# A change to a kernel

A Trainium2 kernel in raw Bass. Each change is traced through the code before it is run; then its result is given, and at the end why.

## The inputs

From the reference program:

~~~python
kernel_name = 'mk_macaron_d1_jaxref_r4_3b79d4'
_drawn_inputs = setup_inputs
def setup_inputs(seed: int=0):
    np.random.seed(seed)
    _w = jnp.asarray
    def _L0_attn_setup():
        import jax, jax.numpy as jnp
        import numpy as np
        from jax import lax
        B, T, HID, NH = (4, 512, 256, 16)
        D = HID // NH
        LN_EPS = 1e-05
        NORM_EPS = 1e-06
        key = jax.random.key(seed)
        ks = jax.random.split(key, 3)
        s = 0.02
        return {'x': jax.random.normal(ks[0], (B, T, HID), jnp.float32), 'ln_g': jnp.ones((HID,), jnp.float32), 'ln_b': jnp.zeros((HID,), jnp.float32), 'w_qkvb': jax.random.normal(ks[1], (HID, 4 * HID), jnp.float32) * s, 'b_qkvb': jnp.zeros((4 * HID,), jnp.float32), 'w_out': jax.random.normal(ks[2], (HID, HID), jnp.float32) * s, 'b_out': jnp.zeros((HID,), jnp.float32)}
    _L0_attn_in = _L0_attn_setup()
    def _L0_ffn_setup():
        import jax, jax.numpy as jnp
        import numpy as np
        D_IN, D_HID = (256, 1024)
        def _ternary(key, shape):
            return jax.random.randint(key, shape, -1, 2).astype(jnp.float32)
        def _tlin(x, w, s):
            return jnp.einsum('bsi,oi->bso', x, w) * s
        key = jax.random.key(seed)
        ks = jax.random.split(key, 12)
        inv = lambda fan: 1.0 / np.sqrt(fan).astype(np.float32)
        return {'x': jax.random.normal(ks[0], (4, 512, D_IN), dtype=jnp.float32), 'w1_w': _ternary(ks[1], (D_HID, D_IN)), 'w1_s': jax.random.uniform(ks[2], (D_HID,), dtype=jnp.float32) * inv(D_IN), 'w2_w': _ternary(ks[3], (D_HID, D_IN)), 'w2_s': jax.random.uniform(ks[4], (D_HID,), dtype=jnp.float32) * inv(D_IN), 'h1_w': _ternary(ks[5], (D_HID, D_HID)), 'h1_s': jax.random.uniform(ks[6], (D_HID,), dtype=jnp.float32) * inv(D_HID), 'h2_w': _ternary(ks[7], (D_HID, D_HID)), 'h2_s': jax.random.uniform(ks[8], (D_HID,), dtype=jnp.float32) * inv(D_HID), 'w3_w': _ternary(ks[9], (D_IN, D_HID)), 'w3_s': jax.random.uniform(ks[10], (D_IN,), dtype=jnp.float32) * inv(D_HID)}
    _L0_ffn_in = _L0_ffn_setup()
    _d = {'L0_attn_x': _L0_attn_in['x'], 'L0_attn_ln_g': _L0_attn_in['ln_g'], 'L0_attn_ln_b': _L0_attn_in['ln_b'], 'L0_attn_w_qkvb': _L0_attn_in['w_qkvb'], 'L0_attn_b_qkvb': _L0_attn_in['b_qkvb'], 'L0_attn_w_out': _L0_attn_in['w_out'], 'L0_attn_b_out': _L0_attn_in['b_out'], 'L0_ffn_w1_w': _L0_ffn_in['w1_w'], 'L0_ffn_w1_s': _L0_ffn_in['w1_s'], 'L0_ffn_w2_w': _L0_ffn_in['w2_w'], 'L0_ffn_w2_s': _L0_ffn_in['w2_s'], 'L0_ffn_h1_w': _L0_ffn_in['h1_w'], 'L0_ffn_h1_s': _L0_ffn_in['h1_s'], 'L0_ffn_h2_w': _L0_ffn_in['h2_w'], 'L0_ffn_h2_s': _L0_ffn_in['h2_s'], 'L0_ffn_w3_w': _L0_ffn_in['w3_w'], 'L0_ffn_w3_s': _L0_ffn_in['w3_s']}
    _x0 = _d['L0_attn_x']
    _d['L0_attn_x'] = jax.random.normal(jax.random.fold_in(jax.random.key(seed), 1), (4, 1024, 256), dtype=_x0.dtype)
    del _x0
    return _d
def setup_inputs(seed=0):
    import zlib
    import numpy as np
    out = dict(_drawn_inputs(seed))
    spreads = {'L0_attn_ln_g': (1.0, 0.2),
     'L0_attn_ln_b': (0.0, 0.1),
     'L0_attn_b_qkvb': (0.0, 0.1),
     'L0_attn_b_out': (0.0, 0.1)}
    factors = {}
    for name, (base, spread) in spreads.items():
        noise = np.random.default_rng([zlib.crc32(name.encode()), seed]).standard_normal(out[name].shape)
        drawn = base * np.exp(spread * noise) if base else spread * noise
        out[name] = jnp.asarray(drawn.astype(out[name].dtype))
    for name, factor in factors.items():
        out[name] = (out[name] * factor).astype(out[name].dtype)
    return out
~~~

## The kernel

This version passes the check below. Parts that the changes do not touch are left out, as marked.

~~~python
from contextlib import ExitStack
import concourse.bass as bass
from concourse import mybir
F32 = mybir.dt.float32
F16 = mybir.dt.float16
ALU = mybir.AluOpType
ACT = mybir.ActivationFunctionType
AX = mybir.AxisListType
P = 128
B, T, HID = 4, 1024, 256
NH, D = 16, 16
FF = 1024
LN_EPS = 1e-5
NORM_EPS = 1e-6
KT_IN = HID // P
KT_FF = FF // P
SLAB_T = 128
SLABS = T // SLAB_T
N = B * SLAB_T
C = 16
CH = SLAB_T // C
HP = P // D
QUADS = P // 32
GB = KT_IN * B
GP = GB // 2
ITEMS = GP * CH
RUNS = 2 * ITEMS
COLS = KT_IN * N
HALVES = 2
HCH = CH // HALVES
HRUNS = RUNS // HALVES
RING = 4
PAR = {}
for _name, _n in (("w1_s", KT_FF), ("w2_s", KT_FF), ("h1_s", KT_FF), ("h2_s", KT_FF), ("w3_s", KT_IN),
                  ("ln_g", KT_IN), ("ln_b", KT_IN), ("b_qkvb", 4 * KT_IN), ("b_out", KT_IN)):
    PAR[_name] = (sum(n for _, n in PAR.values()), _n)
NPAR = sum(n for _, n in PAR.values())
W_AT = {}
for _name, _n in (("w1", KT_IN * FF), ("w2", KT_IN * FF), ("h1", KT_FF * FF), ("h2", KT_FF * FF), ("w3", KT_FF * HID)):
    W_AT[_name] = (sum(n for _, n in W_AT.values()), _n)
W_COLS = sum(n for _, n in W_AT.values())
# ... lines 42 to 44 left out
W_DONE = {name: -(-(at + n) // W_PIECE) for name, (at, n) in W_AT.items()}
KK = [(t, t) for t in range(1, C)]
QK = [(t, t + 1) for t in range(C)]
KK_AT = [HRUNS * t * (t - 1) // 2 for t in range(C + 1)]
DOTS = HALVES * (len(KK) + len(QK))
DOT_KK = [h * len(KK) for h in range(HALVES)]
DOT_QK = [HALVES * len(KK) + h * len(QK) for h in range(HALVES)]
SPLITS = DOT_QK[1] - DOT_KK[1]
PAIR_BUFFERS, HALF_BUFFERS = 4, 3
L2, L3, LO = 2 * KT_FF, 2 * KT_FF + 4 * KT_FF, 2 * KT_FF + 8 * KT_FF
SLOTS = LO + KT_FF
FFN_BANKS = 4
FFN_S, FFN_V = 4 * KT_FF, KT_IN
FFN_U = FFN_S + FFN_V
# ... lines 59 to 73 stand in the diff
E_PROJ = [2, 3, 4, 5, 8, 9, 10, 11]
E_NORM, E_KROOT = 7, 10
E_RETR = [14] + [29 + 16 * c for c in range(CH - 1)]
E_STATE = [E_RETR[0] + 13] + [e + 14 for e in E_RETR[1:]]
E_OUT = 160
LN_B = dict(sum=11, mean=12, square=15, sq_sum=16, var=19, root=25, apply=45, low=47)
LN_NEXT = dict(sum=50, mean=53, square=61, sq_sum=62, var=65, root=109, apply=125, low=127)
LN_ATT = dict(sum=129, mean=131, square=142, sq_sum=143, var=146, root=164, apply=168, y_root=172, low=174)
LN_ATT_FIRST = dict(sum=-18, mean=-15, square=-13, sq_sum=-11, var=-9, root=-4, apply=-2, y_root=4, low=8)
LN_LAST = dict(sum=0, mean=2, square=4, sq_sum=5, var=6, root=8, apply=13, low=13)
LN_SECOND = dict(sum=46, mean=48, square=50, sq_sum=51, var=54, root=60, apply=70, y_root=75, low=80)
QUARTERS = 4
SOLVE_B = {8: "offset", 9: 0, 10: 1, 11: 2, 12: 3}
BESIDE_B = {(1, "d"): "norm"}
# ... lines 88 to 90 left out
BOTH, ONE_FIRST, ONE_LAST = (TICKS, 0, 1, 1), (SLOTS, -18, 20, 18), (SLOTS, 0, 1, 17)
def ticks_of(slot, kind):
    slots, start, head_slots, head_ticks = kind
    def upto(x):
        if x <= head_slots:
            return start + x * head_ticks // head_slots
        rest = TICKS - start - head_ticks
        return start + head_ticks + (x - head_slots) * rest // (slots - head_slots)
    return range(upto(slot), upto(slot + 1))
def is_zero(v):
    return isinstance(v, int) and v == 0
def reads(who, j):
    return ATT_USES[:j + 1].count(who)
def dots_beside(c):
    if 1 <= c < HCH:
        return range(DOT_KK[1] + 5 * (c - 1), DOT_KK[1] + 5 * c)
    if c >= HCH:
        return range(DOT_QK[0] + 4 * (c - HCH), DOT_QK[0] + 4 * (c - HCH) + 4)
    return range(0)
TAKE_STEPS = range(6, C, 2)
PAIR_LEAD = {False: 4, True: 6}
HIGH_LEAD, LOW_LEAD = 4, 3
DOT_TICK = {DOT_KK[0] + i: E_RETR[0] + 2 + 2 * i // 3 for i in range(len(KK))}
# ... lines 114 to 119 stand in the diff
    return [q for q, e in DOT_TICK.items() if e == tick and split in (None, is_split(q))]
def dot(q):
    if q < DOT_QK[0]:
        h, j = divmod(q, len(KK))
        return (False, h) + KK[j]
    h, j = divmod(q - DOT_QK[0], len(QK))
    return (True, h) + QK[j]
def build(nc, x, w, wqkvb, wout, par, out):
    with ExitStack() as ctx:
        def sb(name, shape, dt=F32):
            return ctx.enter_context(nc.sbuf_tensor(name, shape, dt))
        def bank(name):
            return ctx.enter_context(nc.psum_tensor(name, [P, 512], F32))
        def sem(name):
            return ctx.enter_context(nc.semaphore(name))
# ... lines 135 to 145 left out
        quad_ones = sb("quad_ones", [P, QUADS])
        side_ones = sb("side_ones", [P, 2])
        X = sb("X", [P, RING, KT_IN, N])
# ... lines 149 to 157 left out
        hid_lo = [sb(f"hid_lo{i}", [P, KT_FF, N], F16) for i in range(2)]
        KQ = sb("KQ", [P, 2, COLS])
        V = sb("V", [P, COLS])
        beta = sb("beta", [P, COLS])
        U = sb("U", [P, COLS])
        O = sb("O", [P, COLS])
        k_sq = O
        O_in = sb("O_in", [P, COLS])
        k_raw = O_in
        NK = sb("NK", [P, HALVES, KK_AT[C]])
        stage = NK[:, :, :].rearrange("p h n -> p (h n)")
        pairs = sb("pairs", [P, PAIR_BUFFERS, N])
        pairs_hi = sb("pairs_hi", [P, HALF_BUFFERS, N], F16)
        pairs_lo = sb("pairs_lo", [P, HALF_BUFFERS, N], F16)
# ... lines 172 to 193 stand in the diff
        ffn_filled, ffn_read, ffn_added = sem("ffn_filled"), sem("ffn_read"), sem("ffn_added")
        hid_mixed, hid_hi_ready, hid_lo_ready = sem("hid_mixed"), sem("hid_hi_ready"), sem("hid_lo_ready")
        att_filled, att_read_v, att_read_s = sem("att_filled"), sem("att_read_v"), sem("att_read_s")
        att_offset, att_normed, k_rooted, y_inverted, y_rooted = (sem(n) for n in (
# ... lines 198 to 205 stand in the diff
            return par_sb[:, a:a + 1]
        def weight(name, k, m):
            at, n = W_AT[name]
            width = HID if name == "w3" else FF
            a = at + k * width + m * P
            return w_sb[:, a:a + P]
        def slab(s):
            return X[:, bass.ds(s % RING, 1), :, :].rearrange("p s k n -> p (s k) n")
        def both(ap):
            return ap.unsqueeze(1).to_broadcast([P, KT_IN, N])
        def half(ap, h):
            return ap.rearrange("p (g h r t) -> p g h r t", h=HALVES, r=2 * HCH, t=C)[:, :, h, :, :]
        def at_chunk(ap, c):
            return ap.rearrange("p (g c b t) -> p g c b t", c=CH, b=2, t=C)[:, :, c, :, :]
        def packed(ap, n):
            return ap.rearrange("p (g r w) -> p g r w", g=GP, w=n)
        def nk_row(t, c):
            row = NK[:, c // HCH, KK_AT[t]:KK_AT[t + 1]]
# ... lines 224 to 229 stand in the diff
            w = dot(q)[3]
            return buf[:, q % buf.shape[1], 0:HRUNS * w]
        block = ctx.enter_context(nc.Block())
        FIRST, SECOND = (0, 0, 0), (1, 2, 1)
        LAST2, LAST = (2 * SLABS - 2, 0, SLABS - 2), (2 * SLABS - 1, 2, SLABS - 1)
        def calls_of(s):
            return (s * 2, 0, s + 1), (s * 2 + 1, 2, s - 1)
        def run(eng, alone, iteration, norm_only):
            second = (1, 1, "ffn1", 1, 0)
            alone(FIRST, (0, 0, "ffn1", 0, 0), second)
            iteration(0, ONE_FIRST, SECOND, None, ((2, 0, "att", None, 0), None, (3, 2, "ffn1", 2, 1), None))
            norm_only((4, 1, "att", None, 1))
            with eng.Fori(1, SLABS - 2) as s:
                a, b = calls_of(s)
# ... lines 244 to 250 left out
        def squares(job):
            ys = job[4]
            return gate if isinstance(ys, int) and ys == SLABS else xn
        def in_order(s, kind, a, b, jobs, attention, ln, ffn, lag=0):
            calls = [c for c in (a, b) if c]
            for slot in range(kind[0]):
                for tick in ticks_of(slot, kind):
                    for job, at in zip(jobs, (LN_ATT_FIRST, LN_B if a else LN_LAST, LN_NEXT, LN_ATT)):
                        if job:
                            for part in [p for p, e in at.items() if e == tick]:
# ... lines 261 to 268 left out
        def by_itself(call, job, second, ln, ffn, lag=0):
            whole_norm(job, ln)
            for k in range(SLOTS):
                if second:
                    for part in [p for p, e in LN_SECOND.items() if e == k]:
# ... lines 274 to 277 left out
        def _(sp):
            def load(s, slot):
                sp.dma_start(X[:, bass.ds(slot, 1), :, :], x[:, bass.ds(s, 1), :, :]).then_inc(x_loaded, 16)
            def store(s, slot):
                sp.dma_start(out[:, bass.ds(s, 1), :, :], X[:, bass.ds(slot, 1), :, :]).then_inc(stored, 16)
            def stage_piece(i):
                if i >= W_STAGES:
                    sp.wait_ge(w_ready, i - W_STAGES + 1)
# ... lines 286 to 304 left out
                sp.wait_ge(x_loaded, s * 16 + 16 * RING)
                load(s + RING, s % RING)
            for s in range(SLABS - RING, SLABS):
                sp.wait_ge(ffn_added, ((2 * s + 3 if s < SLABS - 2 else SLABS + s) + 1) * FFN_V)
                store(s, s % RING)
            sp.wait_ge(stored, 16 * SLABS)
        @block.gpsimd
        def _(pool):
            pool.memset(average[:, :], 1.0 / HID).then_inc(masks_ready, 1)
            pool.memset(head_ones[:, :], 1.0).then_inc(masks_step, 1)
            pool.wait_ge(masks_step, 1)
            view = head_ones[:, :].rearrange("p (h i) -> p h i", i=D)
            pool.affine_select(out=view, in_=view, compare_op=ALU.is_ge, fill=0.0, base=0,
                               pattern=[[-D, HP], [0, D]], channel_multiplier=1).then_inc(masks_step, 1)
# ... lines 319 to 325 stand in the diff
                i, s, kind, n, _ = job
                if part == "sum":
                    if kind == "ffn1":
                        pool.wait_ge(x_loaded, s * 16 + 16)
                    elif kind == "ffn2":
                        pool.wait_ge(att_read_v, (s + 1) * AV)
                    else:
                        pool.wait_ge(ffn_added, (s + 1) * FFN_V if isinstance(s, int) and s < 2 else (s * 2 - 1) * FFN_V)
                    if not is_zero(i):
                        pool.wait_ge(ln_normed, i * 1)
                    pool.tensor_tensor(feature_sum.unsqueeze(1), slab(s)[:, 0:1, :], slab(s)[:, 1:2, :], ALU.add).then_inc(ln_summed, 1)
                if part == "sq_sum":
                    pool.wait_ge(ln_squared, i * 1 + 1)
                    sq = squares(job)
                    pool.tensor_tensor(feature_sum, sq[:, 0, :], sq[:, 1, :], ALU.add).then_inc(ln_sq_summed, 1)
                if part == "low" and kind != "att":
                    pool.wait_ge(ln_hi, n * 1 + 1)
                    pool.tensor_tensor(xn_lo[:, :, :], xn[:, :, :], xn_hi[:, :, :], ALU.subtract).then_inc(ln_lo, 1)
                if part == "low" and kind == "att":
                    pool.wait_ge(y_rooted, s * 1 + 1)
                    pool.tensor_tensor(xc[:, :, :], xc[:, :, :], both(roots[:, 0, :]), ALU.mult).then_inc(y_scaled, 1)
                    pool.wait_ge(y_scaled, s * 1 + 1)
                    resid = slab(s + RING)
                    pool.tensor_tensor(resid, resid, xc[:, :, :], ALU.add).then_inc(y_added, 1)
            def low(n, u):
                layer, m = divmod(u, KT_FF)
                pool.wait_ge(hid_hi_ready, n * UNITS + (u + 1))
                pool.tensor_tensor(hid_lo[layer % 2][:, m, :], hid[:, u % 3, :], hid_hi[layer % 2][:, m, :],
                                   ALU.subtract).then_inc(hid_lo_ready, 1)
            def ffn(call, k):
                n, _, _ = call
                if k < L2 and k % 2:
                    m = k // 2
                    pool.wait_ge(ffn_read, n * FFN_S + (2 * m + 2))
                    pool.tensor_tensor(hid[:, m % 3, :], hid[:, m % 3, :], gate[:, m % 2, :], ALU.mult).then_inc(hid_mixed, 1)
                    if m >= 1:
                        low(n, m - 1)
                elif k == L2:
                    low(n, KT_FF - 1)
                elif L2 <= k < LO and k % 8 == 7:
                    u = KT_FF + (k - L2) // 8 * 2
                    low(n, u)
                    low(n, u + 1)
            def make_pairs(s, q):
                of_q, h, t, w = dot(q)
                if q == 0:
                    pool.wait_ge(k_ready, s * KT_IN + KT_IN)
                if q >= PAIR_BUFFERS:
# ... lines 374 to 386 stand in the diff
                    pool.wait_ge(dstate_ready, s * CH + c)
                pool.wait_ge(k_turned, s * CH + (c + 1))
                keys = KTr[:, c % 2, :, :].unsqueeze(2)
                pool.tensor_tensor(Kz[:, :, :].rearrange("p g (q w) -> p g q w", w=32),
                                   keys.to_broadcast([P, GP, QUADS, 32]),
                                   quad_ones[:, :].unsqueeze(1).unsqueeze(3).to_broadcast([P, GP, QUADS, 32]),
                                   ALU.mult).then_inc(kz_ready, 1)
            def attention(s, e):
                for q in dots_at(e + LOW_LEAD, True):
                    low_pairs(s, q)
                for split, lead in PAIR_LEAD.items():
                    for q in dots_at(e + lead, split):
                        make_pairs(s, q)
                for c in range(CH):
                    if e == E_RETR[c] + 6:
# ... lines 402 to 408 left out
        def _(act):
            act.wait_ge(par_loaded, 16)
            act.mul(w3_half[:, :], par_sb[:, PAR["w3_s"][0]:PAR["w3_s"][0] + KT_IN], 0.5).then_inc(consts_ready, 1)
            act.mul(ln_gain[:, :], par_sb[:, PAR["ln_g"][0]:PAR["ln_g"][0] + KT_IN],
                    (1.0 + LN_EPS) ** -0.5).then_inc(consts_ready, 1)
            act.wait_ge(consts_ready, 2)
            def ln(part, job):
# ... lines 416 to 427 left out
                if part == "apply":
# ... lines 429 to 433 left out
                    else:
                        act.copy(xn_hi[:, :, :], xn[:, :, :]).then_inc(ln_hi, 1)
            def high(n, u):
# ... lines 437 to 439 left out
                act.copy(hid_hi[layer % 2][:, m, :], hid[:, u % 3, :]).then_inc(hid_hi_ready, 1)
# ... lines 441 to 466 left out
                    for i in range(2):
                        act.wait_ge(ffn_read, n * FFN_S + (KT_FF + u + i + 1))
                        high(n, u + i)
            def project(s, i):
                j, use = PROJ[i], U_PROJ[i]
                which, g = divmod(j, KT_IN)
                cols = slice(g * N, (g + 1) * N)
                ps = att_bank[use % ATT_BANKS][:, :]
                dest = (KQ[:, 1, cols], k_raw[:, cols], V[:, cols], beta[:, cols])[which]
                act.wait_ge(att_filled, s * ATT_U + (use + 1))
                if which == 1:
                    act.activation(k_sq[:, cols], ps, ACT.Square, bias=p("b_qkvb", j))
                act.activation(dest, ps, ACT.Sigmoid if which == 3 else ACT.Identity, bias=p("b_qkvb", j)).then_inc(att_read_s, 1)
# ... lines 480 to 486 stand in the diff
                    high_pairs(s, q)
                for i in range(len(PROJ)):
                    if e == E_PROJ[i] + 1:
                        project(s, i)
                if e == E_KROOT:
                    act.wait_ge(att_step, s * ATT_STEPS + STEP_KNORM)
# ... lines 493 to 500 stand in the diff
                in_order(s, kind, a, b, jobs, attention, ln, ffn, ACT_LAG)
            run(act, alone, iteration, lambda job: whole_norm(job, ln))
        @block.vector
        def _(dve):
            dve.wait_ge(masks_ready, 2)
            of_head = head_ones[:, :].rearrange("p (q b w) -> p q b w", b=2, w=D)[:, :, :, 0]
            nc.vector.tensor_reduce(quad_ones[:, :], of_head, AX.X, ALU.add).then_inc(side_ready, 1)
            nc.vector.tensor_reduce(side_ones[:, :], of_head.rearrange("p q b -> p b q"), AX.X, ALU.add).then_inc(side_ready, 1)
            nc.vector.tensor_scalar(head_minus[:, :], head_ones[:, :], -1.0, None, ALU.mult).then_inc(side_ready, 1)
# ... lines 510 to 517 stand in the diff
                nc.vector.tensor_copy(w_sb[:, i * W_PIECE:(i + 1) * W_PIECE], stage[:, a:a + W_PIECE]).then_inc(w_ready, 1)
            def ln_center(job):
                i, s, _, _, ys = job
                if not is_zero(ys):
                    dve.wait_ge(y_added, ys * 1)
                dve.wait_ge(ln_filled, i * 2 + 1)
                nc.vector.tensor_tensor(xc[:, :, :], slab(s), both(ln_bank[:, :]), ALU.subtract).then_inc(ln_read, 1)
            def ln_offset(job):
                i, s, kind, _, _ = job
                dve.wait_ge(ln_filled, i * 2 + 2)
                if kind == "att":
                    nc.vector.tensor_scalar(roots[:, 1, :], ln_bank[:, :], LN_EPS * LN_EPS / (1 + LN_EPS), None, ALU.add).then_inc(att_offset, 1)
                nc.vector.tensor_scalar(roots[:, 0, :], ln_bank[:, :], LN_EPS, None, ALU.add).then_inc(ln_read, 1)
            def ln_recip(job, quarter=None):
# ... lines 532 to 538 left out
                if quarter is not None:
                    r = r[:, quarter * N // QUARTERS:(quarter + 1) * N // QUARTERS]
                done = nc.vector.reciprocal(r, r)
                if quarter in (None, QUARTERS - 1):
                    done.then_inc(ln_inverted, 1)
            def ln_invert(job):
                ln_offset(job)
                ln_recip(job)
            def ln_part(job, part):
                if isinstance(part, str):
                    dict(center=ln_center, offset=ln_offset, invert=ln_invert, norm=ln_norm)[part](job)
                else:
                    ln_recip(job, part)
            def ln_norm(job):
# ... lines 553 to 559 stand in the diff
                    dve.wait_ge(ln_read, i * 2 + 2)
                    nc.vector.reciprocal(roots[:, 0, :], roots[:, 0, :]).then_inc(y_inverted, 1)
            def ffn_out(call):
                n, off, s = call
                xs = slab(s)
                for m in range(KT_IN):
                    j = FFN_S + m
                    dve.wait_ge(ffn_filled, n * FFN_U + (j + 1))
                    nc.vector.scalar_tensor_tensor(xs[:, m, :], ffn_ps(off, j), w3_half[:, m:m + 1],
                                                   xs[:, m, :], ALU.mult, ALU.add).then_inc(ffn_added, 1)
            def use(s, j):
                dve.wait_ge(att_filled, s * ATT_U + (j + 1))
                return att_bank[j % ATT_BANKS]
            def key_invert(s):
                for g in range(KT_IN):
                    ps = use(s, U_NORM + g)
                    nc.vector.tensor_scalar(k_sq[:, g * N:(g + 1) * N], ps[:, :], NORM_EPS * NORM_EPS, None, ALU.max).then_inc(att_read_v, 1)
                dve.wait_ge(att_read_v, s * AV + reads("V", U_NORM + 1))
                nc.vector.reciprocal(k_sq[:, :], k_sq[:, :]).then_inc(att_step, 1)
            def key_scale(s):
                dve.wait_ge(k_rooted, s * 1 + 1)
                for g in range(KT_IN):
                    cols = slice(g * N, (g + 1) * N)
                    nc.vector.tensor_tensor(KQ[:, 0, cols], k_raw[:, cols], k_sq[:, cols], ALU.mult).then_inc(k_ready, 1)
# ... lines 584 to 590 stand in the diff
                                            ALU.mult).then_inc(att_read_v, 1)
# ... lines 592 to 598 stand in the diff
            def chunk(s, c, beside, call, job):
                count = [STEP_KNORM + c * CHUNK_STEPS]
                def step(ins):
                    count[0] += 1
                    ins.then_inc(att_step, 1)
# ... lines 604 to 634 stand in the diff
                        ffn_out(call)
# ... lines 636 to 662 stand in the diff
                xs = slab(s)
                for m in range(KT_IN):
                    ps = use(s, U_OUT + m)
                    nc.vector.scalar_tensor_tensor(xs[:, m, :], ps[:, :], p("b_out", m), xs[:, m, :],
                                                   ALU.add, ALU.add).then_inc(att_read_v, 1)
                if att_job:
                    ln_norm(att_job)
            def alone(call, job, second):
                ln_center(job)
                ln_invert(job)
                ln_norm(job)
                if second:
                    for i in range(W_PIECES):
                        convert(i)
# ... lines 677 to 684 left out
            def iteration(s, kind, a, b, jobs):
# ... lines 686 to 697 left out
                dve.wait_ge(att_read_s, s * AS + 6)
                for c in range(CH):
# ... lines 700 to 708 left out
        def _(pe):
# ... lines 710 to 729 left out
            def ffn(call, k, starting=False):
                n, off, _ = call
                def loaded(name):
                    if starting:
                        pe.wait_ge(w_ready, W_DONE[name])
                if k < L2:
# ... lines 736 to 741 left out
                    for kk in range(KT_IN):
                        for part, v in enumerate((xn_hi, xn_lo)):
                            mm = nc.tensor.matmul(ffn_ps(off, k), weight(name, kk, m), v[:, kk, :],
                                                  start=kk == 0 and part == 0, stop=kk == KT_IN - 1 and part == 1)
                    mm.then_inc(ffn_filled, 1)
# ... lines 747 to 756 left out
                for i in range(2):
                    j = 2 * KT_FF + layer * KT_FF + 2 * pair + i
                    for part, v in enumerate((hid_hi[layer % 2], hid_lo[layer % 2])):
                        mm = nc.tensor.matmul(ffn_ps(off, j), weight(name, kk, 2 * pair + i), v[:, kk, :],
                                              start=kk == 0 and part == 0, stop=kk == KT_FF - 1 and part == 1)
                    if kk == KT_FF - 1:
                        mm.then_inc(ffn_filled, 1)
            def att_use(s, j):
                i = j - ATT_BANKS
                if i >= 0:
                    if ATT_USES[i] == "V":
                        pe.wait_ge(att_read_v, s * AV + reads("V", i))
                    else:
                        pe.wait_ge(att_read_s, s * AS + reads("S", i))
                elif not is_zero(s):
                    pe.wait_ge(att_read_v, s * AV + (i + 1))
                return att_bank[j % ATT_BANKS]
            def project(s, i):
                ps, j = att_use(s, U_PROJ[i]), PROJ[i]
                for k in range(KT_IN):
                    mm = nc.tensor.matmul(ps[:, :], wqkvb_sb[:, k, j * P:(j + 1) * P], xn[:, k, :], start=k == 0, stop=k == KT_IN - 1)
# ... lines 778 to 784 stand in the diff
                    nc.tensor.matmul(ps[:, 0:w], ones[:, :], pair(pairs_lo, q), start=False, stop=True).then_inc(att_filled, 1)
                    return
                ones = head_ones if dot(q)[0] else head_minus
                nc.tensor.matmul(ps[:, 0:w], ones[:, :], pair(pairs, q), start=True, stop=True).then_inc(att_filled, 1)
            def retrieve(s, c):
# ... lines 790 to 805 stand in the diff
                for m in range(KT_IN):
                    ps = att_use(s, U_OUT + m)
                    for k in range(KT_IN):
                        mm = nc.tensor.matmul(ps[:, :], wout_sb[:, k, m * P:(m + 1) * P], O[:, k * N:(k + 1) * N], start=k == 0, stop=k == KT_IN - 1)
                    mm.then_inc(att_filled, 1)
            def attention(s, e):
                for i in range(len(PROJ)):
                    if e == E_PROJ[i]:
                        if i == 0:
                            pe.wait_ge(att_normed, s * KT_IN + KT_IN)
                        project(s, i)
                if e == E_NORM:
                    pe.wait_ge(att_read_s, s * AS + KT_IN)
                    for g in range(KT_IN):
                        ps = att_use(s, U_NORM + g)
                        nc.tensor.matmul(ps[:, :], head_ones[:, :], k_sq[:, g * N:(g + 1) * N], start=True, stop=True).then_inc(att_filled, 1)
                for c in range(CH):
                    if e == E_RETR[c]:
                        retrieve(s, c)
                    if e == E_STATE[c]:
                        update(s, c)
                for q in dots_at(e):
                    dots(s, q)
                if e == E_OUT:
                    att_out(s)
            def alone(call, job, second):
                by_itself(call, job, second, ln, lambda c, k: ffn(c, k, second is not None))
            def iteration(s, kind, a, b, jobs):
                if is_zero(s):
                    pe.wait_ge(att_w_loaded, 32)
# ... lines 836 to 841 stand in the diff
    import concourse.bacc as bacc
    from concourse.bass_utils import run_bass_kernel_spmd
    def of(name):
        return np.asarray(inputs["L0_" + name])
    def rows(a):
        return np.ascontiguousarray(a.reshape(-1, P, a.shape[-1]).transpose(1, 0, 2))
    x = of("attn_x").reshape(2, 2, SLABS, CH, C, KT_IN, P)
    x = np.ascontiguousarray(x.transpose(6, 2, 5, 0, 3, 1, 4)).reshape(P, SLABS, KT_IN, N)
    vectors = {"w1_s": "ffn_w1_s", "w2_s": "ffn_w2_s", "h1_s": "ffn_h1_s", "h2_s": "ffn_h2_s", "w3_s": "ffn_w3_s",
               "ln_g": "attn_ln_g", "ln_b": "attn_ln_b", "b_qkvb": "attn_b_qkvb", "b_out": "attn_b_out"}
    weights = {"w1": "ffn_w1_w", "w2": "ffn_w2_w", "h1": "ffn_h1_w", "h2": "ffn_h2_w", "w3": "ffn_w3_w"}
    arrays = {
        "x": x,
        "w": np.ascontiguousarray(np.concatenate([rows(of(weights[n]).T).reshape(P, -1) for n in W_AT], axis=1)),
# ... lines 856 to 859 left out
    args = [nc.dram_tensor(f"in_{n}", list(a.shape), F32, kind="ExternalInput").ap() for n, a in arrays.items()]
    out = nc.dram_tensor("out", list(x.shape), F32, kind="ExternalOutput").ap()
    build(nc, *args, out)
    r = run_bass_kernel_spmd(nc, [{f"in_{n}": a for n, a in arrays.items()}], core_ids=[0])
    y = np.asarray(r.results[0]["out"]).reshape(P, SLABS, KT_IN, 2, CH, 2, C)
    return np.ascontiguousarray(y.transpose(3, 5, 1, 4, 6, 2, 0)).reshape(B, T, HID)
~~~

## The check

Each version is built for the chip and then run in the instruction-level simulator with its race detector on. The run must end, and the outputs must be finite and agree with the reference within bounds. A version can fail by a data race, a semaphore race, a deadlock, NaN or inf, wrong values, a read of memory that it has not written, or a refusal by the build. The simulator fills memory that was never written with NaN and refuses most reads of bytes that still belong to an earlier tile. The race detector takes semaphore waits and drains, with what follows from them, as order. Queue order serves between TensorE's matmuls and transposes, except in the row-tile case below; on another engine it does not order a compute instruction's write after an earlier compute instruction's read, whatever the distance. It also counts as data races, when nothing orders them, two engines on one PSUM bank and 32-partition quadrant, reads included; two matmuls from different row tiles of one tiling mode into one bank and quadrant; and two Pool instructions in which different Q7 cores both read or both write the same 16 partitions, the cores being counted from each operand's start partition. A wait on an engine's compute instruction covers its earlier compute instructions. Most reads of SBUF or PSUM bytes last written under another tensor's name are refused, padding included.

## Change 1, to the kernel above

~~~diff
--- before.py
+++ after.py
@@ -59,15 +59,11 @@
 UNITS = 3 * KT_FF
 ATT_BANKS = 2
 PROJ = [2, 3, 0, 1, 6, 7, 4, 5]
-ATT_USES = "SSSS" + "VV" + "SSSS" + "V" * DOTS + "VV"
 U_PROJ = [0, 1, 2, 3, 6, 7, 8, 9]
 U_NORM = 4
-U_DOTS = 10
-U_OUT = U_DOTS + DOTS
-ATT_U = len(ATT_USES)
-AV, AS = ATT_USES.count("V"), ATT_USES.count("S")
+U_SCAN = 10
 STEP_KNORM = 1
-CHUNK_STEPS = 2 + 2 * (C - 1) + 1
+CHUNK_STEPS = 2 + 2 * (C - 1)
 ATT_STEPS = STEP_KNORM + CH * CHUNK_STEPS + 1
 TICKS = 2 * SLOTS
 ACT_LAG, POOL_LAG = 2, 3
@@ -114,6 +110,17 @@
 for _c in range(CH):
     DOT_TICK.update({q: E_RETR[_c] + 3 + 3 * i // 2 for i, q in enumerate(dots_beside(_c))})
 DOT_TICK.update({DOT_QK[1] + i: E_STATE[-1] + 2 + i for i in range(len(QK))})
+U_DOT, U_RETR = {}, {}
+for _e in range(TICKS):
+    for _c in range(CH):
+        if _e == E_RETR[_c]:
+            U_RETR[_c] = U_SCAN + len(U_DOT) + len(U_RETR)
+    for _q in [q for q, e in DOT_TICK.items() if e == _e]:
+        U_DOT[_q] = U_SCAN + len(U_DOT) + len(U_RETR)
+U_OUT = U_SCAN + DOTS + CH
+ATT_USES = "SSSS" + "VV" + "SSSS" + "".join("S" if j in U_RETR.values() else "V" for j in range(U_SCAN, U_OUT)) + "VV"
+ATT_U = len(ATT_USES)
+AV, AS = ATT_USES.count("V"), ATT_USES.count("S")
 def is_split(q):
     return DOT_KK[1] <= q < DOT_QK[1]
 def dots_at(tick, split=None):
@@ -172,22 +179,19 @@
         qk_u = sb("qk_u", [P, N])
         KTr = sb("KTr", [P, 2, GP, 32])
         Kz = sb("Kz", [P, GP, P])
-        UTr = sb("UTr", [P, GP, 32])
         Uz = sb("Uz", [P, GP, 2, 32])
         terms = sb("terms", [P, C, GB, C])
-        resid = sb("resid", [P, GB, C])
-        state = sb("state", [P, GB, 32])
         state_bd = sb("state_bd", [P, GB, P])
         ffn_bank = [bank(f"ffn_bank{i}") for i in range(FFN_BANKS)]
         ln_bank = bank("ln_bank")
         att_bank = [bank(f"att_bank{i}") for i in range(ATT_BANKS)]
         state_bank = bank("state_bank")
-        retr_ps = state_bank[:, 0:GB * 2 * C]
-        dstate_ps = state_bank[:, 256:512]
+        state_ps = state_bank[:, 0:GB * 32]
+        u_ps = state_bank[:, 256:512]
         x_loaded, par_loaded, att_w_loaded, w_staged, stored = (sem(n) for n in (
             "x_loaded", "par_loaded", "att_w_loaded", "w_staged", "stored"))
-        masks_step, masks_ready, side_ready, consts_ready, state_zeroed, w_ready = (sem(n) for n in (
-            "masks_step", "masks_ready", "side_ready", "consts_ready", "state_zeroed", "w_ready"))
+        masks_step, masks_ready, side_ready, consts_ready, u_zeroed, w_ready = (sem(n) for n in (
+            "masks_step", "masks_ready", "side_ready", "consts_ready", "u_zeroed", "w_ready"))
         ln_summed, ln_filled, ln_read, ln_squared, ln_sq_summed, ln_inverted, ln_rooted, ln_normed = (sem(n) for n in (
             "ln_summed", "ln_filled", "ln_read", "ln_squared", "ln_sq_summed", "ln_inverted", "ln_rooted", "ln_normed"))
         ln_hi, ln_lo = sem("ln_hi"), sem("ln_lo")
@@ -198,8 +202,8 @@
             "att_offset", "att_normed", "k_rooted", "y_inverted", "y_rooted"))
         y_scaled, y_added, k_ready, k_turned, pairs_made, pairs_hi_ready, pairs_ready, kz_ready = (sem(n) for n in (
             "y_scaled", "y_added", "k_ready", "k_turned", "pairs_made", "pairs_hi_ready", "pairs_ready", "kz_ready"))
-        retr_ready, resid_ready, q_saved, u_turned, u_ready, dstate_ready, state_ready = (sem(n) for n in (
-            "retr_ready", "resid_ready", "q_saved", "u_turned", "u_ready", "dstate_ready", "state_ready"))
+        resid_ready, resid_taken, u_ready, u_saved, dstate_ready, state_ready = (sem(n) for n in (
+            "resid_ready", "resid_taken", "u_ready", "u_saved", "dstate_ready", "state_ready"))
         att_step, o_ready = sem("att_step"), sem("o_ready")
         def p(name, j):
             a = PAR[name][0] + j
@@ -224,6 +228,9 @@
             return row.rearrange("p (g c b t) -> p g c b t", c=HCH, b=2, t=t)[:, :, c % HCH, :, :]
         def four(ap):
             return ap.rearrange("p (g b) t -> p g b t", b=2)
+        def retr(c):
+            return att_bank[U_RETR[c] % ATT_BANKS][:, 0:GB * 2 * C].rearrange("p (g w) -> p g w", w=2 * C)
+        u_view = u_ps.rearrange("p (g n t) -> p g n t", n=4, t=C)[:, :, 0::3, :]
         def ffn_ps(off, j):
             return ffn_bank[(off + j) % FFN_BANKS][:, :]
         def pair(buf, q):
@@ -319,7 +326,6 @@
             pool.wait_ge(masks_step, 2)
             pool.affine_select(out=view, in_=view, compare_op=ALU.is_ge, fill=0.0, base=D - 1,
                                pattern=[[D, HP], [0, D]], channel_multiplier=-1).then_inc(masks_ready, 1)
-            pool.memset(state[:, :, :], 0.0).then_inc(state_zeroed, 1)
             pool.memset(state_bd[:, :, :], 0.0).then_inc(state_ready, 1)
             pool.wait_ge(side_ready, 5)
             def ln(part, job):
@@ -374,13 +380,13 @@
                     if is_split(q - PAIR_BUFFERS):
                         pool.wait_ge(pairs_ready, s * DOTS + (q - PAIR_BUFFERS + 1))
                     else:
-                        pool.wait_ge(att_filled, s * ATT_U + (U_DOTS + q - PAIR_BUFFERS + 1))
+                        pool.wait_ge(att_filled, s * ATT_U + (U_DOT[q - PAIR_BUFFERS] + 1))
                 later = half(KQ[:, 1 if of_q else 0, :], h)[:, :, :, t:t + 1].to_broadcast([P, GP, 2 * HCH, w])
                 pool.tensor_tensor(packed(pair(pairs, q), w), later, half(KQ[:, 0, :], h)[:, :, :, 0:w], ALU.mult).then_inc(pairs_made if is_split(q) else pairs_ready, 1)
             def low_pairs(s, q):
                 pool.wait_ge(pairs_hi_ready, s * SPLITS + (q - DOT_KK[1] + 1))
                 if is_split(q - HALF_BUFFERS):
-                    pool.wait_ge(att_filled, s * ATT_U + (U_DOTS + q - HALF_BUFFERS + 1))
+                    pool.wait_ge(att_filled, s * ATT_U + (U_DOT[q - HALF_BUFFERS] + 1))
                 pool.tensor_tensor(pair(pairs_lo, q), pair(pairs, q), pair(pairs_hi, q), ALU.subtract).then_inc(pairs_ready, 1)
             def make_kz(s, c):
                 if c >= 1:
@@ -480,7 +486,7 @@
             def high_pairs(s, q):
                 act.wait_ge(pairs_made, s * SPLITS + (q - DOT_KK[1] + 1))
                 if is_split(q - HALF_BUFFERS):
-                    act.wait_ge(att_filled, s * ATT_U + (U_DOTS + q - HALF_BUFFERS + 1))
+                    act.wait_ge(att_filled, s * ATT_U + (U_DOT[q - HALF_BUFFERS] + 1))
                 act.copy(pair(pairs_hi, q), pair(pairs, q)).then_inc(pairs_hi_ready, 1)
             def attention(s, e):
                 for q in dots_at(e + HIGH_LEAD, True):
@@ -493,8 +499,8 @@
                     act.activation(k_sq[:, :], k_sq[:, :], ACT.Sqrt).then_inc(k_rooted, 1)
                 for c in range(CH):
                     if e == E_RETR[c] + 5:
-                        act.wait_ge(resid_ready, s * CH + (c + 1))
-                        act.copy(at_chunk(O[:, :], c), four(retr_ps.rearrange("p (g w) -> p g w", w=2 * C)[:, :, C:2 * C])).then_inc(q_saved, 1)
+                        act.wait_ge(resid_taken, s * CH + (c + 1))
+                        act.copy(at_chunk(O[:, :], c), four(retr(c)[:, :, C:2 * C])).then_inc(att_read_s, 1)
             def alone(call, job, second):
                 by_itself(call, job, second, ln, ffn, ACT_LAG)
             def iteration(s, kind, a, b, jobs):
@@ -510,8 +516,8 @@
             nc.vector.tensor_copy(head_ones16[:, :], head_ones[:, :]).then_inc(side_ready, 1)
             nc.vector.tensor_scalar(head_minus16[:, :], head_ones[:, :], -1.0, None, ALU.mult).then_inc(side_ready, 1)
             dve.wait_ge(consts_ready, 2)
-            dve.wait_ge(state_zeroed, 1)
             dve.wait_ge(side_ready, 5)
+            nc.vector.memset(u_ps, 0.0).then_inc(u_zeroed, 1)
             def convert(i):
                 a = i % W_STAGES * W_PIECE
                 dve.wait_ge(w_staged, 16 * (i + 1))
@@ -553,7 +559,7 @@
                 i, s, kind, _, ys = job
                 dve.wait_ge(ln_rooted, i * 1 + 1)
                 if not is_zero(ys):
-                    dve.wait_ge(att_read_s, ys * AS)
+                    dve.wait_ge(att_read_s, ys * AS - CH)
                 r = roots[:, 1 if kind == "att" else 0, :]
                 nc.vector.tensor_tensor(xn[:, :, :], xc[:, :, :], both(r), ALU.mult).then_inc(ln_normed, 1)
                 if kind == "att":
@@ -584,7 +590,7 @@
                 dve.wait_ge(k_ready, s * KT_IN + KT_IN)
             def take_dots(s, q):
                 of_q, h, t, w = dot(q)
-                ps = packed(use(s, U_DOTS + q)[:, 0:HRUNS * w], w)
+                ps = packed(use(s, U_DOT[q])[:, 0:HRUNS * w], w)
                 if not of_q:
                     nc.vector.tensor_tensor(packed(NK[:, h, KK_AT[t]:KK_AT[t + 1]], w), ps,
                                             half(beta[:, :], h)[:, :, :, t:t + 1].to_broadcast([P, GP, 2 * HCH, w]),
@@ -592,7 +598,7 @@
                     return
                 buf = half(V[:, :], 0)[:, :, :, 0:w] if q % 2 else packed(qk_u[:, 0:HRUNS * w], w)
                 nc.vector.tensor_tensor(buf, ps, half(U[:, :], h)[:, :, :, 0:w], ALU.mult).then_inc(att_read_v, 1)
-                dve.wait_ge(att_read_v, s * AV + reads("V", U_DOTS + q))
+                dve.wait_ge(att_read_v, s * AV + reads("V", U_DOT[q]))
                 summed = nc.vector.tensor_reduce(half(O_in[:, :], h)[:, :, :, t], buf, AX.X, ALU.add)
                 if q == DOTS - 1:
                     summed.then_inc(att_step, 1)
@@ -604,31 +610,30 @@
                 def last_step():
                     dve.wait_ge(att_step, s * ATT_STEPS + count[0])
                 if c == HCH:
-                    dve.wait_ge(att_read_v, s * AV + reads("V", U_DOTS + DOT_KK[c // HCH] + len(KK) - 1))
+                    dve.wait_ge(att_read_v, s * AV + reads("V", U_DOT[DOT_KK[c // HCH] + len(KK) - 1]))
                 if c == 0:
-                    dve.wait_ge(att_read_s, s * AS + AS)
+                    dve.wait_ge(att_read_s, s * AS + len(PROJ))
                     dve.wait_ge(y_added, s * 1 + 1)
                 dots = list(dots_beside(c))
                 if c >= 2:
                     dve.wait_ge(kz_ready, s * CH + (c - 1))
                 nc.vector.transpose(KTr[:, c % 2, :, :], at_chunk(KQ[:, 0, :], c).rearrange("p g b t -> p g (b t)")).then_inc(k_turned, 1)
-                dve.wait_ge(retr_ready, s * CH + (c + 1))
-                retr = retr_ps.rearrange("p (g w) -> p g w", w=2 * C)[:, :, 0:C]
-                nc.vector.tensor_tensor(four(resid[:, :, :]), at_chunk(V[:, :], c), four(retr), ALU.subtract).then_inc(resid_ready, 1)
+                resid = retr(c)[:, :, 0:C]
+                dve.wait_ge(att_filled, s * ATT_U + (U_RETR[c] + 1))
+                nc.vector.tensor_tensor(four(resid), at_chunk(V[:, :], c), four(resid), ALU.subtract).then_inc(resid_ready, 1)
                 dve.wait_ge(resid_ready, s * CH + (c + 1))
                 heads = terms[:, :, :, 0].rearrange("p t g -> p g t")
-                step(nc.vector.tensor_tensor(four(heads), four(resid[:, :, :]), at_chunk(beta[:, :], c), ALU.mult))
-                u = at_chunk(U[:, :], c)
-                last_step()
-                step(nc.vector.tensor_copy(u[:, :, :, 0], four(terms[:, 0, :, 0:1])[:, :, :, 0]))
+                nc.vector.tensor_tensor(four(heads), four(resid), at_chunk(beta[:, :], c), ALU.mult).then_inc(resid_taken, 1)
+                dve.wait_ge(resid_taken, s * CH + (c + 1))
+                step(nc.vector.tensor_copy(u_view[:, :, :, 0], four(terms[:, 0, :, 0:1])[:, :, :, 0]))
                 for t in range(1, C):
                     if c == 0:
                         take_dots(s, DOT_KK[0] + t - 1)
-                        dve.wait_ge(att_read_v, s * AV + reads("V", U_DOTS + DOT_KK[0] + t - 1))
+                        dve.wait_ge(att_read_v, s * AV + reads("V", U_DOT[DOT_KK[0] + t - 1]))
                     last_step()
-                    step(nc.vector.tensor_tensor(four(terms[:, t, :, 1:t + 1]), nk_row(t, c), u[:, :, :, 0:t], ALU.mult))
+                    step(nc.vector.tensor_tensor(four(terms[:, t, :, 1:t + 1]), nk_row(t, c), u_view[:, :, :, 0:t], ALU.mult))
                     last_step()
-                    step(nc.vector.tensor_reduce(u[:, :, :, t], four(terms[:, t, :, 0:t + 1]), AX.X, ALU.add))
+                    step(nc.vector.tensor_reduce(u_view[:, :, :, t], four(terms[:, t, :, 0:t + 1]), AX.X, ALU.add))
                     if job and t in SOLVE_B:
                         ln_part(job, SOLVE_B[t])
                     if call and t == OUT_STEP:
@@ -636,27 +641,23 @@
                     if dots and t in TAKE_STEPS:
                         take_dots(s, dots.pop(0))
                 last_step()
-                nc.vector.transpose(UTr[:, :, :], u.rearrange("p g b t -> p g (b t)")).then_inc(u_turned, 1)
-                dve.wait_ge(u_turned, s * CH + (c + 1))
-                nc.vector.tensor_tensor(Uz[:, :, :, :], UTr[:, :, :].unsqueeze(2).to_broadcast([P, GP, 2, 32]),
-                                        side_ones[:, :].unsqueeze(1).unsqueeze(3).to_broadcast([P, GP, 2, 32]),
-                                        ALU.mult).then_inc(u_ready, 1)
+                nc.vector.transpose(Uz[:, :, :, :].rearrange("p g b w -> p (g b w)"), u_ps).then_inc(u_ready, 1)
                 for q in dots:
                     take_dots(s, q)
                 beside("d")
                 dve.wait_ge(dstate_ready, s * CH + (c + 1))
-                step(nc.vector.tensor_tensor(state[:, :, :], state[:, :, :], dstate_ps.rearrange("p (g w) -> p g w", w=32), ALU.add))
-                last_step()
                 nc.vector.tensor_tensor(state_bd[:, :, :].rearrange("p g (q w) -> p g q w", w=32),
-                                        state[:, :, :].unsqueeze(2).to_broadcast([P, GB, QUADS, 32]),
+                                        state_ps.rearrange("p (g w) -> p g w", w=32).unsqueeze(2).to_broadcast([P, GB, QUADS, 32]),
                                         head_ones[:, :].rearrange("p (q w) -> p q w", w=32).unsqueeze(1).to_broadcast([P, GB, QUADS, 32]),
                                         ALU.mult).then_inc(state_ready, 1)
+                nc.vector.tensor_copy(at_chunk(U[:, :], c), u_view).then_inc(u_saved, 1)
+                dve.wait_ge(u_saved, s * CH + (c + 1))
                 beside("r")
             def att_out(s, att_job):
                 for q in range(DOT_QK[1], DOTS):
                     take_dots(s, q)
                 dve.wait_ge(att_step, (s + 1) * ATT_STEPS)
-                dve.wait_ge(q_saved, s * CH + CH)
+                dve.wait_ge(att_read_s, s * AS + AS)
                 nc.vector.tensor_tensor(O[:, :], O[:, :], O_in[:, :], ALU.add).then_inc(o_ready, 1)
                 if att_job:
                     ln_invert(att_job)
@@ -778,7 +779,7 @@
                 mm.then_inc(att_filled, 1)
             def dots(s, q):
                 pe.wait_ge(pairs_ready, s * DOTS + (q + 1))
-                ps, w = att_use(s, U_DOTS + q), HRUNS * dot(q)[3]
+                ps, w = att_use(s, U_DOT[q]), HRUNS * dot(q)[3]
                 if is_split(q):
                     ones = head_ones16 if dot(q)[0] else head_minus16
                     nc.tensor.matmul(ps[:, 0:w], ones[:, :], pair(pairs_hi, q), start=True, stop=False)
@@ -790,16 +791,17 @@
                 if c == 0:
                     pe.wait_ge(k_ready, s * KT_IN + KT_IN)
                 pe.wait_ge(state_ready, s * CH + (c + 1))
+                ps = att_use(s, U_RETR[c])
                 for g in range(GB):
                     cols = KQ[:, :, :].rearrange("p w (i n) -> p w i n", n=32)[:, :, (g // 2) * CH + c, (g % 2) * C:(g % 2 + 1) * C]
-                    mm = nc.tensor.matmul(retr_ps[:, g * 2 * C:(g + 1) * 2 * C], state_bd[:, g, :], cols, start=True, stop=True)
-                mm.then_inc(retr_ready, 1)
+                    mm = nc.tensor.matmul(ps[:, g * 2 * C:(g + 1) * 2 * C], state_bd[:, g, :], cols, start=True, stop=True)
+                mm.then_inc(att_filled, 1)
             def update(s, c):
                 pe.wait_ge(kz_ready, s * CH + (c + 1))
                 pe.wait_ge(u_ready, s * CH + (c + 1))
-                pe.wait_ge(q_saved, s * CH + (c + 1))
                 for g in range(GP):
-                    mm = nc.tensor.matmul(dstate_ps[:, g * 64:(g + 1) * 64], Kz[:, g, :], Uz[:, g, :, :].rearrange("p b w -> p (b w)"), start=True, stop=True)
+                    mm = nc.tensor.matmul(state_ps[:, g * 64:(g + 1) * 64], Kz[:, g, :], Uz[:, g, :, :].rearrange("p b w -> p (b w)"),
+                                          start=False, stop=True, skip_group_check=True)
                 mm.then_inc(dstate_ready, 1)
             def att_out(s):
                 pe.wait_ge(o_ready, s * 1 + 1)
@@ -836,6 +838,9 @@
                 in_order(s, kind, a, b, jobs, attention, ln, ffn)
             pe.wait_ge(masks_ready, 2)
             pe.wait_ge(side_ready, 5)
+            pe.wait_ge(u_zeroed, 1)
+            pe.wait_ge(state_ready, 1)
+            nc.tensor.matmul(state_ps, state_bd[:, 0, :], state_bd[:, 0:2, :].rearrange("p g w -> p (g w)"), start=True, stop=True)
             run(pe, alone, iteration, lambda job: whole_norm(job, ln))
 def kernel(**inputs):
     import numpy as np
~~~

### Trace

1. The hunks, in order.
- Constants: `ATT_USES`, `U_DOTS`, `U_OUT` move; `U_SCAN = 10`; `CHUNK_STEPS` drops to 2 + 2·15 = 32.
- New tables `U_DOT`, `U_RETR`: retrievals join the two `att_bank` uses, marked "S".
- Buffers: `UTr`, `resid` and `state` go. `state_bank` becomes `state_ps` (columns 0–255) and `u_ps` (256–511).
- Semaphores: `u_zeroed`, `resid_taken` and `u_saved` in; `retr_ready`, `q_saved`, `u_turned` and `state_zeroed` out.
- Helpers `retr(c)` and `u_view`.
- Pool: state memset gone; buffer-reuse waits use `U_DOT`.
- Scalar: `high_pairs` waits use `U_DOT`; the query copy reads `retr(c)` and increments `att_read_s`.
- Vector: `memset(u_ps)`, `ln_norm` wait `ys * AS - CH`, `take_dots` indices, the solve in PSUM, a direct transpose into `Uz`, `state_bd` from PSUM, a U copy; `att_out` waits on `att_read_s`.
- Tensor: `dots` and `retrieve` through `att_use`; `update` accumulates with `start=False`; a zeroing matmul at the start.

2. Counts. C = 16, CH = 8, HCH = 4, so DOTS = 2·(15 + 16) = 62. `DOT_KK` = [0, 15], `DOT_QK` = [30, 46]. U_OUT = 10 + 62 + 8 = 80 and ATT_U = 82, which is even, so bank parity carries from slab to slab. AS = 8 + 8 = 16. The `ln_norm` wait `ys*AS - 8` equals (ys−1)·16 + 8, the projections of the previous slab, as before. `att_read_s` keeps its order: eight projections, then eight copies. The counts agree.

3. Is `CHUNK_STEPS` right? The steps left in a chunk are the first `tensor_copy` and two for each t in 1..15, so 31. Before, the heads product, the copy, 30, and the state add made 33 = 2 + 30 + 1. The new constant is 32 against 31 visible `step(` calls in printed lines. Two of the visible removals are the heads product and the state add, which gives 33 − 2 = 31. Whether `beside` or another omitted line steps cannot be seen.

4. Recount of step 3. The printed old constant is `2 + 2 * (C - 1) + 1` = 33. The old steps are heads (1), copy (1), 30 and state add (1), which is 33, so omitted lines held none. The new chunk therefore makes 31 steps against a constant of 32. With `count` starting at `STEP_KNORM + c * CHUNK_STEPS`, chunk 0 ends with `att_step` = 1 + 31 = 32. Chunk 1 starts at count 33, its first step brings the semaphore to 33, and its first `last_step()` waits for 34. Only the vector engine's own later instructions could supply the missing increment. Is the new constant really 32? `CHUNK_STEPS = 2 + 2 * (C - 1)` = 2 + 30 = 32, yes. Is a second step hidden in the solve? The lines run `step(tensor_copy)`, then per t `step(tensor_tensor)` and `step(tensor_reduce)`. The lines 636 to 662 are all accounted for by the diff except the `ffn_out` branch at `OUT_STEP`, and `beside` is in an unchanged stretch. The old total of 33 would then have passed exactly. The suspicion stands unless unprinted context between hunks contains a step, which the old count excludes. In chunk 1 the vector engine would wait for ever.

5. Query copy against the split dots. `U_RETR[0]` = 10; q = 0..14 (ticks 16 to 25) take uses 11..25; `E_RETR[1]` = 29, so `U_RETR[1]` = 26. `dots_beside(1)` = 15..19 lie at ticks 29 + 3 + 3·i//2 = 32, 33, 35, 36, 38. Hence `U_DOT[15]` = 27 and `U_DOT[16]` = 28. Use 28 shares bank 0 with use 26, so `dots(s, 16)` meets `pe.wait_ge(att_read_s, s * AS + reads("S", i))` with i = 26: s·16 + 10. That tenth increment is the copy for chunk 1.

6. When does the scalar engine issue that copy? At `e == E_RETR[c] + 5` = 34. In the same `attention(s, 34)` call, the earlier line is `for q in dots_at(e + HIGH_LEAD, True)` with HIGH_LEAD = 4: tick 38, so q = 19. `high_pairs(s, 19)` has `is_split(19 - 3)` true and waits `att_filled >= s * ATT_U + (U_DOT[16] + 1)` = s·82 + 29. That value is reached only by the matmul of q = 16.

7. The ring closes. TensorE's q = 16 waits for the scalar copy of chunk 1. The scalar queue holds that copy behind `high_pairs(s, 19)`, which waits for q = 16. The Trainium skill's PSUM page describes the ScalarE queue as strict FIFO, so the copy cannot pass. Nothing else increments `att_read_s` meanwhile; the next scalar increments are behind the same wait. In the old code q = 16 waited only on vector reads, so no ring existed. It holds for the first slab (s = 0) with every schedule.

8. Remaining places, briefly. `u_view` takes n = 0 and n = 3 of 4, so each 64-column group holds u, 0, 0, u. The 32×32 block transpose gives rows 0–15 of the first block and 16–31 of the second, the same as the old `side_ones` mask. The n = 1, 2 columns are zeroed by `memset(u_ps)`.

9. Accumulation. The start matmul multiplies zeroed `state_bd` and sets the written-bits of columns 0–255 after `u_zeroed`; the skill's PSUM page says vector writes neither set nor clear these bits, so the `update` matmuls add. Only one start matmul touches this bank.

10. Bank sharing in `state_bank`. `update` waits `u_ready`. The vector engine touches the bank again only after `dstate_ready`, and between them `take_dots` uses other banks. No conflict. In `att_bank`, the scalar copy waits `resid_taken`, behind both vector accesses. Closed.

11. Operand legality. Every new vector instruction has one PSUM tensor input: `resid` with `V` or `beta`, `u_view` with `nk_row`, `state_ps` with `head_ones`. PSUM writes are fp32. The transpose reads PSUM and writes SBUF, fp32. No refusal is seen.

12. Weighing. The numeric and PSUM design closes. Two waits do not. The ring of steps 5 to 7 rests wholly on printed lines and is met in slab 0, chunk 1, on every schedule. The step count of step 4 would also stall the vector engine in chunk 1, and both give the same kind of failure. The forecast is a hang in the first slab.

Verdict before the run: it deadlocks (chance of passing: 3 in 100).

### Result

The version deadlocked.

~~~text
DeadlockException: Deadlock detected!
simulate(): machine quiescent with 23 timeline(s) still parked — deadlock:
  core 0 I-14229: parked on SemWait { wait: SyncWait { sync_type: semaphore, id: 123, ant_name: Some("ffn_added"), wait_mode: sem_ge_reg, wait_value: None, wait_reg: Some("SP_tmp_101") }, receive_overhead_ns: 0 }
  core 0 I-2445: parked on SemWait { wait: SyncWait { sync_type: semaphore, id: 127, ant_name: Some("att_filled"), wait_mode: sem_ge_imm, wait_value: Some(29), wait_reg: None }, receive_overhead_ns: 8 }
  core 0 I-320: parked on SemWait { wait: SyncWait { sync_type: semaphore, id: 140, ant_name: Some("pairs_hi_ready"), wait_mode: sem_ge_imm, wait_value: Some(5), wait_reg: None }, receive_overhead_ns: 8 }
  core 0 I-4605: parked on SemWait { wait: SyncWait { sync_type: semaphore, id: 149, ant_name: Some("att_step"), wait_mode: sem_ge_imm, wait_value: Some(34), wait_reg: None }, receive_overhead_ns: 7 }
[cut]
~~~

## Trying a fix

Steps 4 and 7 found both faults. ScalarE's `att_filled` 29 is `U_DOT[16] + 1`, Pool's `pairs_hi_ready` 5 is q = 19, VectorE's `att_step` 34 follows 33 increments. Repair: count 31 steps; copy queries on VectorE, because a ScalarE reader ties bank reuse to its queue.

~~~diff
--- before.py
+++ after.py
@@ -64,5 +64,5 @@
 U_SCAN = 10
 STEP_KNORM = 1
-CHUNK_STEPS = 2 + 2 * (C - 1)
+CHUNK_STEPS = 1 + 2 * (C - 1)
 ATT_STEPS = STEP_KNORM + CH * CHUNK_STEPS + 1
 TICKS = 2 * SLOTS
@@ -119,5 +119,5 @@
         U_DOT[_q] = U_SCAN + len(U_DOT) + len(U_RETR)
 U_OUT = U_SCAN + DOTS + CH
-ATT_USES = "SSSS" + "VV" + "SSSS" + "".join("S" if j in U_RETR.values() else "V" for j in range(U_SCAN, U_OUT)) + "VV"
+ATT_USES = "SSSS" + "VV" + "SSSS" + "V" * (DOTS + CH) + "VV"
 ATT_U = len(ATT_USES)
 AV, AS = ATT_USES.count("V"), ATT_USES.count("S")
@@ -498,8 +498,4 @@
                     act.wait_ge(att_step, s * ATT_STEPS + STEP_KNORM)
                     act.activation(k_sq[:, :], k_sq[:, :], ACT.Sqrt).then_inc(k_rooted, 1)
-                for c in range(CH):
-                    if e == E_RETR[c] + 5:
-                        act.wait_ge(resid_taken, s * CH + (c + 1))
-                        act.copy(at_chunk(O[:, :], c), four(retr(c)[:, :, C:2 * C])).then_inc(att_read_s, 1)
             def alone(call, job, second):
                 by_itself(call, job, second, ln, ffn, ACT_LAG)
@@ -560,5 +556,5 @@
                 dve.wait_ge(ln_rooted, i * 1 + 1)
                 if not is_zero(ys):
-                    dve.wait_ge(att_read_s, ys * AS - CH)
+                    dve.wait_ge(att_read_s, ys * AS)
                 r = roots[:, 1 if kind == "att" else 0, :]
                 nc.vector.tensor_tensor(xn[:, :, :], xc[:, :, :], both(r), ALU.mult).then_inc(ln_normed, 1)
@@ -625,4 +621,5 @@
                 heads = terms[:, :, :, 0].rearrange("p t g -> p g t")
                 nc.vector.tensor_tensor(four(heads), four(resid), at_chunk(beta[:, :], c), ALU.mult).then_inc(resid_taken, 1)
+                nc.vector.tensor_copy(at_chunk(O[:, :], c), four(retr(c)[:, :, C:2 * C])).then_inc(att_read_v, 1)
                 dve.wait_ge(resid_taken, s * CH + (c + 1))
                 step(nc.vector.tensor_copy(u_view[:, :, :, 0], four(terms[:, 0, :, 0:1])[:, :, :, 0]))
@@ -658,5 +655,5 @@
                     take_dots(s, q)
                 dve.wait_ge(att_step, (s + 1) * ATT_STEPS)
-                dve.wait_ge(att_read_s, s * AS + AS)
+                dve.wait_ge(att_read_v, s * AV + reads("V", U_OUT - 1))
                 nc.vector.tensor_tensor(O[:, :], O[:, :], O_in[:, :], ALU.add).then_inc(o_ready, 1)
                 if att_job:
~~~

Each chunk now makes exactly 31 counted steps. All 70 scan uses are released by VectorE in their issue order, so q = 16 needs only the head of chunk 1, and no ScalarE instruction stands behind it. AS is 8 again and AV is 74. The copy into `O` follows the `k_ready` wait. The remaining risk lies in left-out lines and in the accumulating PSUM state, which the hang kept largely untested. Chance of passing: 80 in 100.

The patched version passed the check.

The run confirms that both deadlocks are gone; neither repair was tested alone, and the patched version was not run on a chip. The patch cures them but gives up the query copy on ScalarE; issuing it before the `high_pairs` loop would also open the printed ring, though that was not run and the left-out lines may hold other waits. The forecast's "needs only the head of chunk 1" is false: `dots` also waits on `pairs_ready`, which for q = 16 follows ScalarE's `high_pairs(s, 16)`.

## Why change 1 failed

An engine that takes its instructions in order cannot reach an increment that stands behind a wait which needs it; this comes from the code and from the Trainium skill's PSUM page, so a chip would hang too. Before the change, a constant of 33 matched 33 steps, and the bank wait of q = 16 was on vector reads.

The trace in hindsight. Steps 4 and 5 to 7 decided it: both faults are real. The patched version has neither.

Step 1 says that `U_DOTS` moves; the diff removes it, with `U_SCAN = 10` and the table `U_DOT` in its place.

Step 4 excepts the `ffn_out` branch from lines 636 to 662; the call is line 635, which is printed, and the printed body of `ffn_out` makes no step.

Step 7, "In the old code q = 16 waited only on vector reads": `dots` also opened with `pe.wait_ge(pairs_ready, s * DOTS + (q + 1))`; only its bank wait was on vector reads, and no ring followed.

Step 11, "Every new vector instruction has one PSUM tensor input": `memset(u_ps, 0.0)` has none, and the `tensor_copy` into `u_view` and the `tensor_reduce` read `terms` in SBUF. At most one is what holds.

Step 3's doubt about steps in left-out lines is settled by the message's 34. The patched version keeps the PSUM accumulation and transpose of steps 8 to 10 and passes in the simulator.

To carry over. When a step is added to or removed from a counted chain, recount the calls against the per-chunk constant; when a read joins a shared PSUM bank rotation, walk each in-order queue to see whether the releasing read sits behind a wait that needs the next use of that bank or anything queued after that use.
